# A change to a kernel

A Trainium2 kernel in raw Bass. Each change is traced through the code before it is run; then its result is given, and at the end why.

## The kernel

This version passes the check below. Parts that the changes do not touch are left out, as marked.

~~~python
from contextlib import ExitStack
import numpy as np
import concourse.bass as bass
from concourse import mybir
F32, I32, F16, BF16, U16 = mybir.dt.float32, mybir.dt.int32, mybir.dt.float16, mybir.dt.bfloat16, mybir.dt.uint16
ALU, ACT, AX = mybir.AluOpType, mybir.ActivationFunctionType, mybir.AxisListType
P = 128
D = 128
NODES, EDGES = 50000, 25000
GB = 4
BLOCK = P * GB
SLOT = 6
NB = -(-NODES // BLOCK)
# ... lines 14 to 16 left out
J = TURN * -(-EDGES // (P * TURN))
EPAD = P * J
TURNS = J // TURN
ROW = D + 4
# ... lines 21 to 23 left out
WS = 2
LOW = 256
HIGH = NPAD // LOW
# ... lines 27 to 31 left out
RING, HOTS = 8, 3
BANK_BIT, ROW_BITS, HALF_WORDS = 28, 15, 4
STEPB = 6
WORDS = STEPB + 2
STEPS = -(-(TILES + J - 1) // (HOTS * STEPB)) * HOTS * STEPB
BATCHES = STEPS // STEPB
# ... lines 38 to 47 left out
class Phase:
# ... lines 49 to 58 left out
    def sb(self, name, shape, dt=F32):
        return self.stack.enter_context(self.nc.sbuf_tensor(f"{self.name}_{name}", shape, dt))
    def ps(self, name, shape, dt=F32):
        return self.stack.enter_context(self.nc.psum_tensor(f"{self.name}_{name}", shape, dt))
    def sem(self, name):
        s = self.nc.alloc_semaphore(f"{self.name}_{name}")
        self.sems.append(s)
        return s
# ... lines 67 to 74 left out
    base, order = 0, False
def slot_sems(ph, name, slots=SLOT):
    sems = Slots(ph.sem(f"{name}{s}") for s in range(slots))
    if name in ph.freed_names:
        sems.base = 1
        ph.freed.append(sems)
    return sems
def order_sem(ph, name, per_turn=1):
# ... lines 83 to 85 left out
        sems.base = SLOT * per_turn
        ph.freed.append(sems)
    return sems
def done(engine, sems, turn, s, per_turn=1):
# ... lines 90 to 93 left out
def free(engine, sems, turn, s, per_turn=1):
# ... lines 95 to 100 left out
def bank_free(engine, sems, turn, s, per_turn=1, banks=1):
# ... lines 102 to 111 left out
def constants(nc, keep, stack):
    def sb(name, shape, dt=F32):
        return stack.enter_context(nc.sbuf_tensor(name, shape, dt))
    keep.ident, keep.ones = sb("ident", [P, P]), sb("ones", [P, P])
    keep.ident_h, keep.ones_h = sb("ident_h", [P, P], F16), sb("ones_h", [P, P], F16)
    keep.tri_h, keep.iota_h = sb("tri_h", [P, P], F16), sb("iota_h", [P, LOW], F16)
    keep.ones_b, keep.ident_b = sb("ones_b", [P, P], BF16), sb("ident_b", [P, P], BF16)
    keep.eps, keep.minus_half, keep.minus_one = (sb(n, [P, GB]) for n in ("eps", "minus_half", "minus_one"))
    keep.node_of, keep.from_one, keep.chunk_no = sb("node_of", [P, TILE]), sb("from_one", [P, STEPS]), sb("chunk_no", [P, 2])
    keep.node_no = sb("node_no", [P, 2])
# ... lines 122 to 157 left out
        pay = ph.sb("pay", [P, J, words])
        dig = ph.sb("dig", [P, J])
        key_i = ph.sb("key_i", [P, J], I32)
        onehot = ph.sb("onehot", [P, SLOTS, GC, digits], F16)
        digs = ph.sb("digs", [P, SLOTS, GC])
        place = ph.sb("place", [P, SLOTS, GC])
        place_i = ph.sb("place_i", [P, SLOTS, GC], I32)
        pay_s = ph.sb("pay_s", [P, SLOTS, GC, words])
        junk = ph.sb("junk", [P, 4, digits])
        hist = ph.sb("hist", [P, digits], F16)
        zero_h = ph.sb("zero_h", [P, P], F16)
        one_row = ph.sb("one_row", [P, digits])
        upto = ph.sb("upto", [P, digits])
        base = ph.sb("base", [P, digits])
        banks = ph.ps("banks", [P, 8, 512])
        hist_ps, total_ps, before_ps = (banks[:, i, :] for i in range(3))
        run_ps = [banks[:, 3 + q, :] for q in range(4)]
        loaded, digit_ready = ph.sem("loaded"), ph.sem("digit_ready")
        chain = ph.sem("chain")
        digs_ready, hot_ready, hot_used = ph.sem("digs_ready"), ph.sem("hot_ready"), ph.sem("hot_used")
        hist_done, hist_read = ph.sem("hist_done"), ph.sem("hist_read")
        sums_done, base_ready = ph.sem("sums_done"), ph.sem("base_ready")
        digs2_ready, hot2_ready = ph.sem("digs2_ready"), ph.sem("hot2_ready")
        run_ready, ranked = ph.sem("run_ready"), ph.sem("ranked")
        placed, go = ph.sem("placed"), ph.sem("go")
        scattered, written = slot_sems(ph, "scattered", SLOTS), slot_sems(ph, "written", SLOTS)
# ... lines 184 to 186 left out
            def _(sp):
                pass_on(sp, scattered, written)
            @block.scalar
            def _(act):
                ph.free_slots(act)
# ... lines 192 to 285 left out
        ends = ph.sb("ends", [P, 2, J], I32)
        ends_in = ph.sem("ends_in")
        n = 16 if attr is not None else 0
        @block.sync
        def _(sp):
            keys = (dst, src) if attr is not None else (src, dst)
            for i, a in enumerate(keys):
                sp.dma_start(ends[:, i, :], a.rearrange("(p j) -> p j", p=P)).then_inc(ends_in, 16)
            if attr is not None:
                sp.dma_start(pay[:, :, 2:2 + ATT_IN], attr.rearrange("(p j) a -> p j a", p=P)).then_inc(loaded, 16)
        @block.gpsimd
        def _(pool):
            pool.wait_ge(ends_in, 32)
            pool.tensor_copy(pay[:, :, 0], ends[:, 0, :]).then_inc(loaded, 1)
            pool.tensor_copy(pay[:, :, 1], ends[:, 1, :]).then_inc(loaded, 1)
# ... lines 301 to 303 left out
    def load(block, ph, pay, loaded):
        @block.sync
        def _(sp):
            sp.dma_start(pay[:, :, :], rows.rearrange("(p j) w -> p j w", p=P)).then_inc(loaded, 16)
        return 16
    return load
def linked(engine, sem):
    n = [0]
    def link(ins):
        n[0] += 1
        ins.then_inc(sem, 1)
        engine.wait_ge(sem, n[0])
    return link
class Edges:
    pass
def edge_tables(nc, keep, name, rows, words, stack, full):
    e = Edges()
    def sb(n, shape, dt=F32):
        return stack.enter_context(nc.sbuf_tensor(f"{name}_{n}", shape, dt))
# ... lines 323 to 328 left out
        e.key_i = sb("key_i", [P, J], I32)
# ... lines 330 to 333 left out
        e.same = [sb(f"same{t}", [P, 2, P]) for t in range(2)]
# ... lines 335 to 339 left out
        ph = more.enter_context(Phase(nc, name + "t"))
        pay, key = ph.sb("pay", [P, J, words]), ph.sb("key", [P, J])
        after, before = ph.sb("after", [P, 1]), ph.sb("before", [P, 1])
# ... lines 343 to 347 left out
        loaded, chain, preset = ph.sem("loaded"), ph.sem("chain"), ph.sem("preset")
# ... lines 349 to 351 left out
        def _(act):
            act.dma_start(pay[:, :, :], view).then_inc(loaded, 16)
            act.wait_ge(preset, 2)
            act.dma_start(after[0:P - 1, :], view[1:P, 0, 0:1]).then_inc(loaded, 16)
            act.dma_start(before[1:P, :], view[0:P - 1, J - 1, 0:1]).then_inc(loaded, 16)
# ... lines 357 to 403 left out
        def _(pe):
            pe.wait_ge(diag_ready, 2)
            pe.matmul(spread[:, :, :], keep.ones[:, :], diag[:, :, :], start=True, stop=True).then_inc(spread_done, 1)
# ... lines 407 to 442 left out
    cand, whole, ends = ph.sb("cand", [P, heads, 2, P]), ph.sb("whole", [P, heads]), ph.sb("ends", [P, 2, heads])
# ... lines 444 to 447 left out
        self.engine, self.sem, self.first, self.n = engine, sem, first, 0
# ... lines 449 to 455 left out
    bound, width = pool.to_reg(NPAD - 1), agg.shape[1]
# ... lines 457 to 468 left out
        weighed, added, summed = ph.sem("weighed"), ph.sem("added"), ph.sem("summed")
# ... lines 470 to 512 left out
            def _(pe):
                pe.wait_ge(summed, groups)
                pe.matmul(carry_ps[:, 0:D], e.carry[:, :], rows[:, J - 1, 0:D], start=True, stop=True).then_inc(carried, 1)
def edge_sum(nc, keep, name, e, agg, prepare):
    out_width = agg.shape[1]
    with Phase(nc, name, freed="written") as ph:
# ... lines 519 to 522 left out
        scattered, written = slot_sems(ph, "scattered", SLOTS), slot_sems(ph, "written", SLOTS)
        step, summed = ph.sem("step"), ph.sem("summed")
# ... lines 525 to 527 left out
            def _(act):
                ph.free_slots(act)
            @block.sync
            def _(sp):
                pass_on(sp, scattered, written)
# ... lines 533 to 572 left out
            def _(pe):
                pe.wait_ge(summed, TURNS * SLOTS)
                pe.matmul(carry_ps[:, 0:D], e.carry[:, :], msg[:, SLOTS - 1, GC - 1, 0:D], start=True, stop=True)\
                    .then_inc(carried, 1)
def walk_tables(nc, keep, name, rows, words, stack, kept=None, krel_rows=None):
# ... lines 578 to 581 left out
    def sb(n, shape, dt=F32):
        return (stack if kept is None else kept).enter_context(nc.sbuf_tensor(f"{name}_{n}", shape, dt))
    e.other_i, e.krel = sb("other_i", [P, J], I32), sb("krel", [P, STEPS])
    e.table, e.close = sb("table", [1, BATCHES, WORDS], I32), sb("close", [1, TILES], I32)
    def lay_out(ph, block, banks, banks_free):
        pay, key_i = ph.sb("pay", [EQ, TILE, words]), ph.sb("key_i", [EQ, TILE], I32)
        high_i, low_i = ph.sb("high_i", [EQ, TILE], I32), ph.sb("low_i", [EQ, TILE], I32)
        high, low = ph.sb("high", [EQ, TILE], BF16), ph.sb("low", [EQ, TILE], BF16)
        first, starts, seen = ph.sb("first", [EQ, 2]), ph.sb("starts", [EQ, 2]), ph.sb("seen", [EQ, 2])
        begun, opened = ph.sb("begun", [EQ, 2, STEPS], BF16), ph.sb("opened", [EQ, 2, TILES], BF16)
# ... lines 592 to 597 left out
        loaded, chain, marked, counted = ph.sem("loaded"), ph.sem("chain"), ph.sem("marked"), ph.sem("counted")
# ... lines 599 to 605 left out
        def load(engine):
            engine.dma_start(pay[:, :, :], rows.rearrange("(q r) w -> q r w", q=EQ)).then_inc(loaded, 16)
# ... lines 608 to 612 left out
        def _(act):
            act.wait_ge(turned, 1)
            act.activation(e.other_i[:, :].rearrange("p (q h) -> p h q", h=2), other_ps[:, :, 0:EQ], ACT.Copy)
            if krel_rows is not None:
# ... lines 617 to 620 left out
                for b, (_, n) in enumerate(STEP_BLOCKS):
                    act.activation(krel_b[0:n, b, :], krel_ps[0:n, b, :], ACT.Copy).then_inc(krel_copied, 1)
# ... lines 623 to 627 left out
        def _(dve):
# ... lines 629 to 654 left out
            flat = [a[:, :, :].rearrange("o b k -> o (b k)") for a in (chunk_i, tile_i)]
# ... lines 656 to 668 left out
            dve.sem_inc(related, 1)
        @block.tensor
        def _(pe):
# ... lines 672 to 683 left out
            for of, to in ((high, high_ps), (low, low_ps)):
                for h in range(2):
                    ins = pe.matmul(to[:, 0:STEPS], of[:, h * P:(h + 1) * P], chosen[:, h, :], start=h == 0, stop=h == 1)
            ins.then_inc(keyed, 1)
            if krel_rows is not None:
                for b, (first, n) in enumerate(STEP_BLOCKS):
# ... lines 690 to 694 left out
                for b, (first, n) in enumerate(STEP_BLOCKS):
                    ins = pe.transpose(krel_ps[0:n, b, :], e.krel[:, first:first + n], keep.ident[:, :])
                ins.then_inc(krel_turned, 1)
    if krel_rows is not None:
        return e, lambda block, more, banks, banks_free: lay_out(more.enter_context(Phase(nc, name + "w")), block, banks, banks_free)
    with Phase(nc, name + "w") as ph:
        banks = ph.ps("banks", [P, 8, 512])
        with nc.Block() as block:
            lay_out(ph, block, banks, lambda pe: None)
# ... lines 704 to 788 stand in the diff
        hot = ph.sb("hot", [P, HOTS, STEPB, TILE])
        ev = ph.sb("ev", [P, EV, 2, width])
        bank = ph.ps("bank", [P, RING * 512])
        got = [ph.sem(f"got{n}") for n in range(7)]
        ready, hot_ready, steps_done = ph.sem("ready"), ph.sem("hot_ready"), ph.sem("steps_done")
# ... lines 794 to 802 stand in the diff
                    pool.wait_ge(got[g % 7], 64 * (g // 7 + 1))
                    pool.sem_inc(ready, 1)
                for g in range(J // 4):
                    for c in range(4 * g, 4 * g + 4):
                        pool.indirect_dma_start(out=rows[:, c, 0:fetched], out_offset=None, in_=table,
                                                in_offset=bass.IndirectOffsetOnAxis(ap=e.other_i[:, c:c + 1], axis=0))\
                            .then_inc(got[g % 7], 16)
                    if g >= 2:
# ... lines 811 to 828 stand in the diff
                    ins = pe.matmul(bank[:, k * 512:k * 512 + 2 * width], keep.ident_h[:, :],
# ... lines 830 to 858 stand in the diff
                act.wait_ge(cleared, 1)
                for k in range(RING - 1):
                    start.begin(act, 0, k, tile_bank(k), False).then_inc(begun, 1)
                act.sem_inc(steps_done, HOTS * STEPB)
                def tiles(turn, last):
                    for k in range(LAST_TILES if last else TILE_TURN):
                        if k % 4 == 0:
                            _, v = nc.values_load_multi_w_load_instructions(
                                e.close[0:1, bass.ds(turn * TILE_TURN + k, 4)], engines=[mybir.EngineType.Activation], min_val=0,
                                max_val=(1 << 31) - 1, skip_runtime_bounds_check_because="walk_tables counts steps")
                        act.wait_ge(stored[k % EV], turn * (16 * TILE_TURN // EV) + 16 * (k // EV + 1))
                        act.wait_ge(steps_done, v[k % 4] & 511)
                        start.take(act, k, ev[:, k % EV, :, :], tile_bank(k)).then_inc(taken, 1)
                        act.wait_ge(taken, turn * TILE_TURN + k + 1)
                        start.begin(act, turn, k + RING - 1, tile_bank(k + RING - 1), last).then_inc(begun, 1)
                with act.Fori(0, TILE_TURNS) as turn:
                    tiles(turn, False)
# ... lines 876 to 881 stand in the diff
                    for k in range(LAST_TILES if last else TILE_TURN):
                        sp.wait_ge(taken, turn * TILE_TURN + k + 2)
                        sp.dma_start(tile_rows(out, turn, k), ev[:, k % EV, :, :]).then_inc(stored[k % EV], 16)
                        if not last or k + FED < LAST_TILES:
                            start.load(sp, turn, k + FED)
                with sp.Fori(0, TILE_TURNS) as turn:
                    tiles(turn, False)
                tiles(TILE_TURNS, True)
                for k in range(EV):
                    sp.wait_ge(stored[k], 16 * (TILES // EV + 1))
class FromZero:
    def __init__(self, width):
        self.width = width
    def memory(self, ph):
        self.zeros, self.zeroed = ph.sb("zeros", [P, 2, self.width]), ph.sem("zeroed")
# ... lines 897 to 899 left out
    def load(self, sp, turn, k):
        pass
# ... lines 902 to 906 left out
class FromRows:
    def __init__(self, own):
        self.own = own
    def memory(self, ph):
        self.fed = ph.sb("fed", [P, FED, 2, ROW])
        self.loaded = [ph.sem(f"loaded{n}") for n in range(FED)]
    def prepare(self, dve, rows):
        pass
    def load(self, sp, turn, k):
        sp.dma_start(self.fed[:, k % FED, :, :], tile_rows(self.own, turn, k)).then_inc(self.loaded[k % FED], 16)
# ... lines 917 to 934 left out
class PrepareGatv2:
    steps = (HEADS - 1) * GC
    def __init__(self, keep, xt, wl, bl_parts, alpha):
        self.keep, self.xt, self.wl, self.bl_parts, self.alpha = keep, xt, wl, bl_parts, alpha
    def start(self, block, ph, msg, cleared, written):
# ... lines 940 to 944 left out
        def _(act):
            def copy(turn, c):
                if c % GC == 0:
                    s = c // GC
                    after(act, self.xl_ready, turn, c, GC + 1, TURN)
                    act.activation(xg[:, s % 2].rearrange("p k n -> p (k n)"),
                                   self.xt[:, bass.ds((turn * TURN + c) * P, GC * P)], ACT.Copy).then_inc(copied, 1)
# ... lines 952 to 975 left out
    def __call__(self, dve, turn, s, msg, count, add_before):
        ready = [0] * GC
        def head(k, h):
            c = s * GC + k
            part, weight = self.xl_ps[k][:, h * D:(h + 1) * D], self.alpha[:, h, bass.ds(turn * TURN + c, 1)]
            if h == 1:
                dve.wait_ge(self.first_head, turn * TURN + c + 1)
            else:
                count.wait(ready[k])
            ready[k] = count(dve.scalar_tensor_tensor(msg[:, s, k, 0:D], part, weight, msg[:, s, k, 0:D],
                                                      ALU.mult, ALU.add))
        for k in range(0, GC, 2):
# ... lines 988 to 993 left out
            count.wait(ready[pair[-1]])
            dve.sem_inc(self.used, len(pair))
# ... lines 996 to 1004 left out
        self.engine, self.sem, self.first, self.per_turn, self.n = engine, sem, turn * per_turn, per_turn, 0
# ... lines 1006 to 1022 left out
def norm_sums(dve, aside, r, stats, mv, done):
    for g in range(GB):
        ins = dve.bn_stats(stats[:, g, :], r[:, g, :])
    aside(ins)
    aside.wait()
    dve.sem_inc(aside.sem, 1)
    aside.n += 1
    for g in range(GB):
        ins = dve.bn_aggr(mv[:, g, :], stats[:, g, :])
# ... lines 1032 to 1048 left out
        ins = act.activation(out[:, g, 0:D], r[:, g, :], ACT.Identity, bias=shift[:, g:g + 1], scale=rstd[:, g:g + 1])
# ... lines 1050 to 1052 left out
        ins = dve.tensor_scalar(out[:, g, 0:D], r[:, g, :], mv[:, g, 0:1], rstd[:, g:g + 1], ALU.subtract, ALU.mult)
# ... lines 1054 to 1059 left out
def pipeline(engine, *stages, per_turn=SLOT, total=NB, written_out=False):
    most = max(lag for lag, _ in stages)
    first = most // per_turn + 1
    def steps(turn, peeled):
# ... lines 1064 to 1067 left out
    for turn in range(first):
        steps(turn, True)
    if written_out:
        for turn in range(first, total // per_turn):
# ... lines 1072 to 1075 left out
    for turn in range(total // per_turn, -(-(total + most) // per_turn)):
        steps(turn, True)
def node_sage(nc, keep, x_turned, agg, w, bias, y1, by_source):
    with Phase(nc, "n0", freed="turned added stored y_ready x1_ready sums_ready meaned inverted") as ph:
# ... lines 1080 to 1082 left out
        shift, q, part = ph.sb("shift", [P, SLOT, GB]), ph.sb("q", [P, SLOT, 2, GB]), ph.sb("part", [P, SLOT, GB])
# ... lines 1084 to 1092 left out
        chain, parts_split, parts_in = ph.sem("chain"), ph.sem("parts_split"), ph.sem("parts_in")
# ... lines 1094 to 1096 left out
        turned, moved, y_ready, x1_ready, steps = (
            slot_sems(ph, "turned"), slot_sems(ph, "moved"), slot_sems(ph, "y_ready"), slot_sems(ph, "x1_ready"), ph.sem("steps"))
# ... lines 1099 to 1102 left out
        with nc.Block() as block:
            @block.sync
            def _(sp):
                sp.dma_start(wa[:, :], w[0:D, :]).then_inc(weights, 16)
                sp.dma_start(wb[:, :], w[D:2 * D, :]).then_inc(weights, 16)
                sp.dma_start(b[:, :], bias.unsqueeze(0)).then_inc(weights, 16)
# ... lines 1109 to 1112 left out
                def load(turn, s, used):
                    sp.wait_ge(turned[s], used)
                    sp.dma_start(ag[:, s], block_rows(agg, turn, s)).then_inc(ag_in[s], 16)
                    sp.wait_ge(y_ready[s], used)
                    sp.dma_start(xt[:, s], block_turned(x_turned, turn, s)).then_inc(x_in[s], 16)
                every_block(sp, load)
            @block.gpsimd
            def _(pool):
                pool.wait_ge(cleared, 2)
                def degree(turn, s):
# ... lines 1123 to 1129 left out
                    st(pool.tensor_tensor(part[:, s, :], q[:, s, 0, :], ninths[:, :], ALU.mult))
                    st.wait()
                    pool.tensor_tensor(part[:, s, :], part[:, s, :], keep.ones[:, 0:GB], ALU.add).then_inc(mixed[s], 1)
                def factor(turn, s):
                    done(pool, mixed, turn, s)
                    free(pool, stored, turn, s, 16)
                    pool.tensor_tensor(o[:, s, :, D + 1], part[:, s, :], q[:, s, 0, :], ALU.mult).then_inc(added[s], 1)
# ... lines 1137 to 1149 stand in the diff
                pe.wait_ge(w_ready, 1)
                pe.wait_ge(parts_in, 16 * 3 * GB)
                def turn_over(turn, s):
                    done(pe, meaned, turn, s)
                    bank_free(pe, moved, turn, s, 1, BANKS)
                    for g in range(GB):
                        ins = pe.transpose(at_ps[s % BANKS][:, g, :], ag[:, s, g, 0:D], keep.ident[:, :])
                    ins.then_inc(turned[s], 1)
                def product(turn, s):
# ... lines 1159 to 1161 left out
                    pe.matmul(y_ps[s % YBANKS][:, :, :], keep.ones_b[0:3, :], bias_parts[:, :, :], start=True, stop=False, skip_group_check=True)
                    for g in range(GB):
                        pe.matmul(y_ps[s % YBANKS][:, g, :], xt[:, s, g, :], wa[:, :], start=False, stop=False, skip_group_check=True)
                        ins = pe.matmul(y_ps[s % YBANKS][:, g, :], at[:, s, g, :], wb[:, :], start=False, stop=g == GB - 1,
                                        skip_group_check=True)
# ... lines 1167 to 1169 left out
            def _(act):
                ph.free_slots(act)
                act.wait_ge(cleared, 2)
                def apply(turn, s):
# ... lines 1174 to 1177 left out
                    act.activation(o[:, s, :, D + 2], rq[:, s, 0, :], ACT.Copy, scale=81.0).then_inc(inverted[s], 1)
# ... lines 1179 to 1186 left out
                def move(turn, s):
                    done(act, turned, turn, s)
                    free(act, y_ready, turn, s)
                    act.activation(at[:, s], at_ps[s % BANKS][:, :, :], ACT.Copy).then_inc(moved[s], 1)
# ... lines 1191 to 1194 left out
            def _(dve):
# ... lines 1196 to 1202 left out
                dve.sem_inc(parts_split, 1)
                dve.sem_inc(w_ready, 1)
                def sums(turn, s):
# ... lines 1206 to 1211 left out
                    dve.sem_inc(steps, 1)
# ... lines 1213 to 1236 left out
def node_gcn(nc, keep, y1, agg, w, beta, x2, beside):
    with Phase(nc, "n1", freed="xp_ready turned y_ready sums_ready stored out_ready") as ph:
# ... lines 1239 to 1247 left out
        weights, chain, w_ready, w_turned, w_made = (ph.sem(n) for n in ("weights", "chain", "w_ready", "w_turned", "w_made"))
# ... lines 1249 to 1251 left out
        sums_ready, rstd_ready, pool_step, steps = slot_sems(ph, "sums_ready"), slot_sems(ph, "rstd_ready"), ph.sem("pool_step"), ph.sem("steps")
        more = ph.stack.enter_context(ExitStack())
        with nc.Block() as block:
            rest = beside(block, more)
            @block.sync
            def _(sp):
                for to, of in zip((w1, w2), w):
                    sp.dma_start(to[:, :], of).then_inc(weights, 16)
                def load(turn, s, used):
                    sp.wait_ge(sums_ready[s], used)
                    sp.dma_start(ys[:, s], block_rows(y1, turn, s)).then_inc(y_in[s], 16)
                    sp.wait_ge(xp_ready[s], used)
                    sp.dma_start(ag[:, s], block_rows(agg, turn, s)).then_inc(ag_in[s], 16)
                every_block(sp, load)
# ... lines 1266 to 1277 left out
            def _(pe):
# ... lines 1279 to 1289 left out
                def product(turn, s):
# ... lines 1291 to 1293 left out
                    for g in range(GB):
                        ins = pe.matmul(y_ps[s % YBANKS][:, g, :], xt[:, s, g, :], wm[:, :], start=False, stop=g == GB - 1,
                                        skip_group_check=True)
# ... lines 1297 to 1359 left out
ATT_PARTS = ((0, 0), (0, 1), (0, 2), (1, 0), (1, 1), (2, 0))
PARTS_IN = len(ATT_PARTS) * ATT_IN + 3
def gatv2_weights(nc, keep, stack, w, edges, att):
    g = Keep()
    def sb(name, shape, dt=F32):
        return stack.enter_context(nc.sbuf_tensor(f"gat2_{name}", shape, dt))
    g.wl, g.wr, g.att = sb("wl", [P, HD]), sb("wr", [P, HD]), sb("att", [P, HD])
    g.edge, g.bl_parts = sb("edge", [PARTS_IN, HD], BF16), sb("bl_parts", [3, HD], BF16)
    def lay_out(block, more):
        ph = more.enter_context(Phase(nc, "g2w"))
        both, conv = ph.sb("both", [1, 3, HD]), ph.sb("conv", [1, D])
        part, bias_part = ([ph.sb(f"{n}{i}", [1, HD], BF16) for i in range(3)] for n in ("part", "bias_part"))
        we, we_rest = ph.sb("we", [ATT_IN, HD]), ph.sb("we_rest", [ATT_IN, HD])
        we_part = [ph.sb(f"we_part{i}", [ATT_IN, HD], BF16) for i in range(3)]
        loaded, chain, summed, edge_in, spread = (ph.sem("loaded"), ph.sem("chain"), ph.sem("summed"), ph.sem("edge_in"),
                                                 ph.sem("spread"))
        @block.sync
        def _(sp):
            sp.dma_start(both[0:1, 0, :], w["bl"].unsqueeze(0)).then_inc(loaded, 16)
            sp.dma_start(both[0:1, 1, :], w["br"].unsqueeze(0)).then_inc(loaded, 16)
            sp.dma_start(we[:, :], w["We"]).then_inc(loaded, 16)
            sp.dma_start(conv[:, :], w["conv_bias"].unsqueeze(0)).then_inc(loaded, 16)
            sp.dma_start(g.wl[:, :], w["Wl"]).then_inc(edge_in, 16)
            sp.dma_start(g.wr[:, :], w["Wr"]).then_inc(edge_in, 16)
            sp.dma_start(g.att[:, :], w["att"].rearrange("h d -> (h d)").partition_broadcast(P)).then_inc(edge_in, 16)
            sp.dma_start(att[:, :, :], edges.rearrange("(p j) w -> p j w", p=P)[:, :, 2:WD]).then_inc(edge_in, 16)
# ... lines 1386 to 1428 left out
        no_edges, biased, begun = ph.sb("no_edges", [P, GB, D]), ph.sem("biased"), ph.sem("begun")
        with nc.Block() as block:
            @block.sync
            def _(sp):
                for k in range(GB):
                    sp.dma_start(no_edges[:, k, :], conv_bias.partition_broadcast(P)).then_inc(biased, 16)
                sp.wait_ge(biased, 16 * GB)
                with sp.Fori(0, NB) as b:
                    sp.dma_start(agg.rearrange("(b p g) d -> b p g d", p=P, g=GB)[bass.ds(b, 1)].squeeze(0), no_edges[:, :, :])\
                        .then_inc(begun, 16)
                sp.wait_ge(begun, 16 * NB)
# ... lines 1440 to 1524 left out
def softmax(nc, keep, e, heads, logits, out, name, make_logits=None, top=None, total=None):
# ... lines 1526 to 1528 left out
        chain, ready, done = ph.sem("chain"), ph.sem("ready"), ph.sem("done")
# ... lines 1530 to 1547 left out
            def _(act):
                act.wait_ge(ready, 1)
                act.activation(out, logits, ACT.Exp).then_inc(done, 1)
            @block.tensor
            def _(pe):
                for n in range(2):
                    spread_ends(pe, keep, heads, mem[1], mem[5], mem[6], mem[7], 2 * heads * (n + 1))
def gatv2_edges(nc, keep, e, g, w, x, agg):
    with ExitStack() as stack:
        xt = stack.enter_context(nc.sbuf_tensor("xt_kept", [P, J * P], F32))
        logits = stack.enter_context(nc.sbuf_tensor("logits", [P, HEADS, J], F32))
        alpha = stack.enter_context(nc.sbuf_tensor("alpha", [P, HEADS, J], F32))
# ... lines 1560 to 1562 left out
def gat_edges(nc, keep, name, e, on_dst, krel_rows, h, a_nodes, a_edges, agg):
    with ExitStack() as stack:
        def sb(n, shape):
            return stack.enter_context(nc.sbuf_tensor(f"{name}_{n}", shape, F32))
# ... lines 1567 to 1570 left out
            krel = ph.sb("krel", [P, SLICES_IN, SLICE * P], BF16)
            hot = ph.sb("hot", [P, 2, 2, SLICE * P], BF16)
            found, turned = ph.sb("found", [P, GAT_HEADS, STEPS]), ph.sb("turned", [P, GAT_HEADS, len(STEP_BLOCKS), P])
            ordered = ph.sb("ordered", [EQ, GAT_HEADS, 2, P])
            banks = ph.ps("banks", [P, 8, 512])
            got = [ph.sem(f"got{n}") for n in range(7)]
            loaded, node_ready, split, parts_ready = (ph.sem(n) for n in ("loaded", "node_ready", "split", "parts_ready"))
            krel_in, hot_ready, hot_used = [ph.sem(f"krel_in{n}") for n in range(SLICES_IN)], ph.sem("hot_ready"), ph.sem("hot_used")
# ... lines 1579 to 1676 left out
                def _(act):
                    act.wait_ge(turn_ready, 1)
                    for a in range(GAT_HEADS):
                        for b, (_, n) in enumerate(STEP_BLOCKS):
                            act.activation(turned[0:n, a, b, :], banks[0:n, 5 + a, b * P:(b + 1) * P], ACT.Copy).then_inc(moved, 1)
                    act.wait_ge(summed, 1)
                    act.activation(ordered[:, :, :, :].rearrange("q a h r -> q (a h r)"), banks[0:EQ, 7, :], ACT.Copy).then_inc(in_order, 1)
# ... lines 1684 to 1746 left out
                def load(turn, s):
                    free(sp, residual, turn, s)
                    sp.dma_start(xs[:, s], block_rows(x2, turn, s)).then_inc(x_in[s], 16)
                    sp.dma_start(ag[:, s], block_rows(agg, turn, s)).then_inc(ag_in[s], 16)
# ... lines 1751 to 1919 left out
    def load(self, sp, turn, s, used, h, agg):
        sp.wait_ge(self.u_ready[s], used)
        sp.dma_start(self.hs[:, s], block_rows(h, turn, s)).then_inc(self.h_in[s], 16)
        sp.dma_start(self.ag[:, s], block_rows(agg, turn, s)).then_inc(self.ag_in[s], 16)
# ... lines 1924 to 1998 left out
                def load(turn, s, used):
                    sp.wait_ge(turned[s], used)
                    sp.wait_ge(added[s], used)
                    sp.dma_start(xs[:, s], block_rows(x3, turn, s)).then_inc(x_in[s], 16)
                    a.load(sp, turn, s, used, h3, agg)
# ... lines 2004 to 2273 left out
                def _(act):
                    act.wait_ge(ready, 1)
                    act.activation(exps[:, :, :], vals[:, :, :], ACT.Exp).then_inc(raised, 1)
                    act.wait_ge(turned, 1)
                    for i in range(GAT_HEADS):
                        act.activation(by_half(share[:, i, :]), turned_share(i), ACT.Copy)
# ... lines 2280 to 2290 left out
                def _(sp):
                    sp.wait_ge(out_ready, 1)
                    sp.dma_start(shares_edges.rearrange("a (p j) -> p a j", p=P), out[:, :, :]).then_inc(stored, 16)
                    sp.wait_ge(stored, 16)
                    sp.dma_start(back[:, :, :], shares_edges.rearrange("a (q r) -> q a r", q=EQ)).then_inc(loaded, 16)
# ... lines 2296 to 2327 left out
            def _(pool):
                for i in range(STEPS):
                    if i % STEPB == 0:
                        pool.wait_ge(steps_done, i + STEPB)
                    ins = pool.tensor_scalar(hot[:, i // STEPB % HOTS, i % STEPB, :], keep.node_of[:, :], e.krel[:, i:i + 1], None,
                                             ALU.is_equal)
                    if i % STEPB == STEPB - 1:
                        ins.then_inc(hot_ready, 1)
# ... lines 2336 to 2364 left out
                def load(turn, s):
                    upto(sp, owned, turn, s, SLOT)
                    sp.dma_start(rows_of(hs, s), pair_rows(h4, turn, s)).then_inc(h_in[s % SLOT], 16)
                    upto(sp, begun, turn, s, SLOT, 2)
                    sp.dma_start(rows_of(ss, s), pair_rows(s4, turn, s)).then_inc(s_in[s % SLOT], 16)
# ... lines 2370 to 2454 left out
            def _(sp):
                sp.dma_start(key[:, :], view).then_inc(loaded, 16)
                sp.dma_start(raw[:, :, :], attr.rearrange("(p j) a -> p j a", p=P)).then_inc(attr_in, 16)
                sp.dma_start(ends[:, :], src.rearrange("(p j) -> p j", p=P)).then_inc(ends_in, 16)
                sp.wait_ge(preset, 1)
                sp.dma_start(after_i[0:P - 1, :], view[1:P, 0:1]).then_inc(loaded, 16)
# ... lines 2461 to 2471 left out
            def _(pe):
                pe.wait_ge(counted, 1)
                pe.matmul(total_ps[:, :], keep.ones[:, :], count[:, :], start=True, stop=True).then_inc(summed, 1)
            @block.gpsimd
            def _(pool):
                pool.wait_ge(loaded, 32)
                pool.wait_ge(ends_in, 16)
                pool.tensor_copy(pay[:, :, 0], key[:, :]).then_inc(laid, 1)
                pool.tensor_copy(pay[:, :, 1], ends[:, :]).then_inc(laid, 1)
            @block.scalar
            def _(act):
                act.wait_ge(attr_in, 16)
                act.activation(pay[:, :, 2:WD], raw[:, :, :], ACT.Copy).then_inc(laid, 1)
                act.wait_ge(laid, 3)
                act.dma_start(target.rearrange("(p j) w -> p j w", p=P), pay[:, :, :]).then_inc(stored, 16)
                act.wait_ge(stored, 16)
# ... lines 2488 to 2564 left out
~~~

## The check

Each version is built for the chip and then run in the instruction-level simulator with its race detector on. The run must end, and the outputs must be finite and agree with the reference within bounds. A version can fail by a data race, a semaphore race, a deadlock, NaN or inf, wrong values, a read of memory that it has not written, or a refusal by the build. The simulator fills memory that was never written with NaN and refuses most reads of bytes that still belong to an earlier tile. The race detector takes semaphore waits and drains, with what follows from them, as order. Queue order serves between TensorE's matmuls and transposes, except in the row-tile case below; on another engine it does not order a compute instruction's write after an earlier compute instruction's read, whatever the distance. It also counts as data races, when nothing orders them, two engines on one PSUM bank and 32-partition quadrant, reads included; two matmuls from different row tiles of one tiling mode into one bank and quadrant; and two Pool instructions in which different Q7 cores both read or both write the same 16 partitions, the cores being counted from each operand's start partition. A wait on an engine's compute instruction covers its earlier compute instructions. Most reads of SBUF or PSUM bytes last written under another tensor's name are refused, padding included.

## Change 1, to the kernel above

~~~diff
--- before.py
+++ after.py
@@ -704,85 +704,74 @@
     return e
 def tile_rows(a, turn, k):
     return a.rearrange("(b p h) d -> b p h d", p=P, h=2)[bass.ds(turn * TILE_TURN + k, 1)].squeeze(0)
-EARLY = 0
 FEW = 7
-assert HIGH == J and J % FEW == 0
+BASE_TURN, BASE_BATCH = 10, 32
+assert HIGH == J and J % FEW == 0 and J // FEW < BASE_TURN * HOTS <= BASE_BATCH and BASE_BATCH + J // FEW < BATCHES
 class BySource:
     def __init__(self, nc, stack, src, dst, target):
         self.ends, self.target = (src, dst), target
         self.pay = stack.enter_context(nc.sbuf_tensor("by_src_pay", [P, J, WS], F32))
         self.place_i = stack.enter_context(nc.sbuf_tensor("by_src_place_i", [P, J], I32))
-    def rank(self, nc, keep, ph, block, banks):
-        digits, pay = HIGH, self.pay
-        ends = ph.sb("ends", [P, WS, J], I32)
-        beside, key_i = ph.sb("beside", [P, digits + J], F16), ph.sb("key_i", [P, J], I32)
-        same, earlier = ph.sb("same", [P, FEW, digits + J], F16), ph.sb("earlier", [P, FEW, FEW], F16)
-        base_of, before_it = ph.sb("base_of", [P, FEW, digits]), ph.sb("before_it", [P, J])
-        hist, hist_h, base = ph.sb("hist", [P, digits]), ph.sb("hist_h", [P, digits], F16), ph.sb("base", [P, digits])
-        one_row, total, place = ph.sb("one_row", [P, digits]), ph.sb("total", [P, digits]), ph.sb("place", [P, J])
-        total_ps, before_ps = (banks[:, i, :] for i in range(2))
-        ends_in, loaded, chain = (ph.sem(n) for n in ("ends_in", "loaded", "chain"))
-        hist_ready, sums_done, sums_read, self.placed = (ph.sem(n) for n in ("hist_ready", "sums_done", "sums_read", "placed"))
-        self.scattered, self.loaded = [ph.sem(f"scattered{n}") for n in range(7)], loaded
-        dig = beside[:, digits:digits + J]
-        @block.sync
-        def _(sp):
-            for i, a in enumerate(self.ends):
-                sp.dma_start(ends[:, i, :], a.rearrange("(p j) -> p j", p=P)).then_inc(ends_in, 16)
-        @block.scalar
-        def _(act):
-            act.wait_ge(ends_in, 16 * WS)
-            for i in range(WS):
-                act.activation(pay[:, :, i], ends[:, i, :], ACT.Copy).then_inc(loaded, 1)
-        @block.vector
-        def _(dve):
-            link = linked(dve, chain)
-            dve.memset(one_row[:, :], 1.0)
-            dve.tensor_tensor(earlier[:, :, :], keep.iota_h[:, 0:FEW].unsqueeze(1).broadcast_to([P, FEW, FEW]),
-                              keep.iota_h[:, 0:FEW].unsqueeze(2).broadcast_to([P, FEW, FEW]), ALU.is_lt)
-            dve.tensor_copy(beside[:, 0:digits], keep.iota_h[:, 0:digits])
-            dve.wait_ge(ends_in, 16 * WS)
-            link(dve.tensor_scalar(key_i[:, :], ends[:, 0, :], LOW.bit_length() - 1, None, ALU.logical_shift_right))
-            link(dve.tensor_copy(dig, key_i[:, :]))
-            for d in range(0, digits, FEW):
-                link(dve.tensor_tensor(same[:, :, 0:J], dig.unsqueeze(1).broadcast_to([P, FEW, J]),
-                                       beside[:, d:d + FEW].unsqueeze(2).broadcast_to([P, FEW, J]), ALU.is_equal))
-                link(dve.tensor_reduce(hist[:, d:d + FEW], same[:, :, 0:J], AX.X, ALU.add))
-            dve.tensor_copy(hist_h[:, :], hist[:, :]).then_inc(hist_ready, 1)
-            dve.wait_ge(sums_done, 1)
-            link(dve.tensor_tensor_scan(total[:, :], one_row[:, :], total_ps[:, 0:digits], 0.0, ALU.mult, ALU.add))
-            link(dve.tensor_tensor(base[:, :], total[:, :], total_ps[:, 0:digits], ALU.subtract))
-            link(dve.tensor_tensor(base[:, :], base[:, :], before_ps[:, 0:digits], ALU.add))
-            dve.sem_inc(sums_read, 1)
-            for c in range(0, J, FEW):
-                wide = digits + c + FEW
-                link(dve.tensor_tensor(same[:, :, 0:wide], beside[:, 0:wide].unsqueeze(1).broadcast_to([P, FEW, wide]),
-                                       dig[:, c:c + FEW].unsqueeze(2).broadcast_to([P, FEW, wide]), ALU.is_equal))
-                dve.tensor_tensor(base_of[:, :, :], same[:, :, 0:digits], base[:, :].unsqueeze(1).broadcast_to([P, FEW, digits]), ALU.mult)
-                link(dve.tensor_tensor(same[:, :, wide - FEW:wide], same[:, :, wide - FEW:wide], earlier[:, :, :], ALU.mult))
-                dve.tensor_reduce(place[:, c:c + FEW], base_of[:, :, :], AX.X, ALU.add)
-                link(dve.tensor_reduce(before_it[:, c:c + FEW], same[:, :, digits:wide], AX.X, ALU.add))
-            link(dve.tensor_tensor(place[:, :], place[:, :], before_it[:, :], ALU.add))
-            dve.tensor_copy(self.place_i[:, :], place[:, :]).then_inc(self.placed, 1)
-        @block.tensor
-        def _(pe):
-            pe.wait_ge(hist_ready, 1)
-            pe.matmul(total_ps[:, 0:digits], keep.ones_h[:, :], hist_h[:, :], start=True, stop=True)
-            pe.matmul(before_ps[:, 0:digits], keep.tri_h[:, :], hist_h[:, :], start=True, stop=True).then_inc(sums_done, 1)
-            pe.wait_ge(sums_read, 1)
+    def memory(self, keep, ph, total_ps, before_ps):
+        digits = HIGH
+        self.keep, self.total_ps, self.before_ps = keep, total_ps, before_ps
+        self.edges_in = ph.sb("ends", [P, WS, J], I32)
+        self.beside, self.key_i = ph.sb("beside", [P, digits + J], F16), ph.sb("key_i", [P, J], I32)
+        self.same, self.earlier = ph.sb("same", [P, FEW, digits + J], F16), ph.sb("earlier", [P, FEW, FEW], F16)
+        self.base_of, self.before_it = ph.sb("base_of", [P, FEW, digits]), ph.sb("before_it", [P, J])
+        self.hist, self.hist_h, self.base = ph.sb("hist", [P, digits]), ph.sb("hist_h", [P, digits], F16), ph.sb("base", [P, digits])
+        self.one_row, self.total, self.place = ph.sb("one_row", [P, digits]), ph.sb("total", [P, digits]), ph.sb("place", [P, J])
+        self.ends_in, self.loaded, self.chain = (ph.sem(n) for n in ("ends_in", "loaded", "chain"))
+        self.hist_ready, self.sums_done, self.placed = (ph.sem(n) for n in ("hist_ready", "sums_done", "placed"))
+        self.dig = self.beside[:, digits:digits + J]
+    def load(self, sp):
+        for i, a in enumerate(self.ends):
+            sp.dma_start(self.edges_in[:, i, :], a.rearrange("(p j) -> p j", p=P)).then_inc(self.ends_in, 16)
+    def keep_ends(self, act):
+        act.wait_ge(self.ends_in, 16 * WS)
+        for i in range(WS):
+            act.activation(self.pay[:, :, i], self.edges_in[:, i, :], ACT.Copy).then_inc(self.loaded, 1)
+    def find_digits(self, dve):
+        digits, keep = HIGH, self.keep
+        self.link = linked(dve, self.chain)
+        dve.memset(self.one_row[:, :], 1.0)
+        dve.tensor_tensor(self.earlier[:, :, :], keep.iota_h[:, 0:FEW].unsqueeze(1).broadcast_to([P, FEW, FEW]),
+                          keep.iota_h[:, 0:FEW].unsqueeze(2).broadcast_to([P, FEW, FEW]), ALU.is_lt)
+        dve.tensor_copy(self.beside[:, 0:digits], keep.iota_h[:, 0:digits])
+        dve.wait_ge(self.ends_in, 16 * WS)
+        self.link(dve.tensor_scalar(self.key_i[:, :], self.edges_in[:, 0, :], LOW.bit_length() - 1, None, ALU.logical_shift_right))
+        self.link(dve.tensor_copy(self.dig, self.key_i[:, :]))
+    def count_digits(self, dve, d):
+        same = self.same
+        self.link(dve.tensor_tensor(same[:, :, 0:J], self.dig.unsqueeze(1).broadcast_to([P, FEW, J]),
+                                    self.beside[:, d:d + FEW].unsqueeze(2).broadcast_to([P, FEW, J]), ALU.is_equal))
+        self.link(dve.tensor_reduce(self.hist[:, d:d + FEW], same[:, :, 0:J], AX.X, ALU.add))
+        if d + FEW == HIGH:
+            dve.tensor_copy(self.hist_h[:, :], self.hist[:, :]).then_inc(self.hist_ready, 1)
+    def sum_counts(self, pe):
+        digits, keep = HIGH, self.keep
+        pe.wait_ge(self.hist_ready, 1)
+        pe.matmul(self.total_ps, keep.ones_h[:, :], self.hist_h[:, :], start=True, stop=True)
+        pe.matmul(self.before_ps, keep.tri_h[:, :], self.hist_h[:, :], start=True, stop=True).then_inc(self.sums_done, 1)
+    def find_base(self, dve):
+        dve.wait_ge(self.sums_done, 1)
+        self.link(dve.tensor_tensor_scan(self.total[:, :], self.one_row[:, :], self.total_ps, 0.0, ALU.mult, ALU.add))
+        self.link(dve.tensor_tensor(self.base[:, :], self.total[:, :], self.total_ps, ALU.subtract))
+        self.link(dve.tensor_tensor(self.base[:, :], self.base[:, :], self.before_ps, ALU.add))
+    def find_places(self, dve, c):
+        digits, same, wide = HIGH, self.same, HIGH + c + FEW
+        self.link(dve.tensor_tensor(same[:, :, 0:wide], self.beside[:, 0:wide].unsqueeze(1).broadcast_to([P, FEW, wide]),
+                                    self.dig[:, c:c + FEW].unsqueeze(2).broadcast_to([P, FEW, wide]), ALU.is_equal))
+        dve.tensor_tensor(self.base_of[:, :, :], same[:, :, 0:digits], self.base[:, :].unsqueeze(1).broadcast_to([P, FEW, digits]), ALU.mult)
+        self.link(dve.tensor_tensor(same[:, :, wide - FEW:wide], same[:, :, wide - FEW:wide], self.earlier[:, :, :], ALU.mult))
+        dve.tensor_reduce(self.place[:, c:c + FEW], self.base_of[:, :, :], AX.X, ALU.add)
+        self.link(dve.tensor_reduce(self.before_it[:, c:c + FEW], same[:, :, digits:wide], AX.X, ALU.add))
+    def keep_places(self, dve):
+        self.link(dve.tensor_tensor(self.place[:, :], self.place[:, :], self.before_it[:, :], ALU.add))
+        dve.tensor_copy(self.place_i[:, :], self.place[:, :]).then_inc(self.placed, 1)
     def scatter(self, pool, c, landed):
         return pool.indirect_dma_start(out=self.target, out_offset=bass.IndirectOffsetOnAxis(ap=self.place_i[:, c:c + 1], axis=0),
                                        in_=self.pay[:, c, :], in_offset=None).then_inc(landed, 16)
-    def scatter_early(self, pool):
-        pool.wait_ge(self.loaded, WS)
-        pool.wait_ge(self.placed, 1)
-        for c in range(EARLY):
-            self.scatter(pool, c, self.scattered[c // 4 % 7])
-            if c % 4 == 3 and c >= 11:
-                g = c // 4 - 2
-                pool.wait_ge(self.scattered[g % 7], 64 * (g // 7 + 1))
-        for g in range(max(EARLY // 4 - 2, 0), EARLY // 4):
-            pool.wait_ge(self.scattered[g % 7], 64 * (g // 7 + 1))
 def walk(nc, keep, name, e, rows, table, summed, out, start, by_source=None):
     width, fetched = out.shape[1], table.shape[1]
     with Phase(nc, name) as ph:
@@ -794,9 +783,10 @@
         begun, taken, cleared = ph.sem("begun"), ph.sem("taken"), ph.sem("cleared")
         stored = [ph.sem(f"stored{k}") for k in range(EV)]
         start.memory(ph)
+        if by_source is not None:
+            beside = 2 * width
+            by_source.memory(keep, ph, bank[:, beside:beside + HIGH], bank[:, 512 + beside:512 + beside + HIGH])
         with nc.Block() as block:
-            if by_source is not None:
-                by_source.rank(nc, keep, ph, block, bank[:, :].rearrange("p (b w) -> p b w", b=RING))
             @block.gpsimd
             def _(pool):
                 def landed(g):
@@ -811,18 +801,30 @@
                         landed(g - 2)
                 landed(J // 4 - 2)
                 landed(J // 4 - 1)
-                if by_source is not None:
-                    by_source.scatter_early(pool)
             @block.vector
             def _(dve):
                 start.prepare(dve, rows)
-                with dve.Fori(0, BATCHES // HOTS) as turn:
-                    for s in range(HOTS):
-                        dve.wait_ge(steps_done, turn * (HOTS * STEPB) + (s + 1) * STEPB)
-                        for k in range(STEPB):
-                            ins = dve.tensor_scalar(hot[:, s, k, :], keep.node_of[:, :],
-                                                    e.krel[:, bass.ds(turn * (HOTS * STEPB) + s * STEPB + k, 1)], None, ALU.is_equal)
-                        ins.then_inc(hot_ready, 1)
+                def make_hots(turn, s):
+                    dve.wait_ge(steps_done, turn * (HOTS * STEPB) + (s + 1) * STEPB)
+                    for k in range(STEPB):
+                        ins = dve.tensor_scalar(hot[:, s, k, :], keep.node_of[:, :],
+                                                e.krel[:, bass.ds(turn * (HOTS * STEPB) + s * STEPB + k, 1)], None, ALU.is_equal)
+                    ins.then_inc(hot_ready, 1)
+                if by_source is None:
+                    with dve.Fori(0, BATCHES // HOTS) as turn:
+                        for s in range(HOTS):
+                            make_hots(turn, s)
+                    return
+                by_source.find_digits(dve)
+                for b in range(BATCHES):
+                    make_hots(b // HOTS, b % HOTS)
+                    if b < J // FEW:
+                        by_source.count_digits(dve, b * FEW)
+                    if b == BASE_BATCH:
+                        by_source.find_base(dve)
+                    if 0 < b - BASE_BATCH <= J // FEW:
+                        by_source.find_places(dve, (b - BASE_BATCH - 1) * FEW)
+                by_source.keep_places(dve)
             @block.tensor
             def _(pe):
                 for k in range(RING):
@@ -830,29 +832,40 @@
                                     keep.iota_h[:, 0:1].broadcast_to([P, 2 * width]), start=True, stop=True)
                 ins.then_inc(cleared, 1)
                 flat, flat_rows = e.table[:, :, :].rearrange("o b w -> o (b w)"), rows[:, :, :].rearrange("p j w -> p (j w)")
-                with pe.Fori(0, BATCHES // HOTS) as turn:
+                def add_steps(turn, s):
+                    why = "walk_tables counts steps, chunks and tiles"
+                    word = []
+                    for part in range(0, WORDS, HALF_WORDS):
+                        word += nc.values_load_multi_w_load_instructions(
+                            flat[0:1, bass.ds(turn * (HOTS * WORDS) + s * WORDS + part, HALF_WORDS)],
+                            engines=[mybir.EngineType.PE], min_val=0, max_val=(1 << 31) - 1,
+                            skip_runtime_bounds_check_because=why)[1]
+                    pe.wait_ge(hot_ready, turn * HOTS + s + 1)
+                    pe.wait_ge(ready, word[STEPB] & 255)
+                    pe.wait_ge(begun, word[STEPB + 1] & 255)
+                    for k in range(STEPB):
+                        row = nc.s_assert_within(word[k] % (1 << ROW_BITS), 0, (J - 1) * ROW, skip_runtime_bounds_check_because=why)
+                        to = nc.s_assert_within(word[k] >> (BANK_BIT - 9), 0, (RING - 1) * 512, skip_runtime_bounds_check_because=why)
+                        for h in range(2):
+                            ins = pe.matmul(bank[:, bass.ds(to + h * width, summed)], hot[:, s, k, h * P:(h + 1) * P],
+                                            flat_rows[:, bass.ds(row, summed)], start=False, stop=False, skip_group_check=True)
+                        ins.then_inc(steps_done, 1)
+                first = 0
+                if by_source is not None:
+                    first = BASE_TURN
+                    with pe.Fori(0, first) as turn:
+                        for s in range(HOTS):
+                            add_steps(turn, s)
+                    by_source.sum_counts(pe)
+                with pe.Fori(first, BATCHES // HOTS) as turn:
                     for s in range(HOTS):
-                        why = "walk_tables counts steps, chunks and tiles"
-                        word = []
-                        for part in range(0, WORDS, HALF_WORDS):
-                            word += nc.values_load_multi_w_load_instructions(
-                                flat[0:1, bass.ds(turn * (HOTS * WORDS) + s * WORDS + part, HALF_WORDS)],
-                                engines=[mybir.EngineType.PE], min_val=0, max_val=(1 << 31) - 1,
-                                skip_runtime_bounds_check_because=why)[1]
-                        pe.wait_ge(hot_ready, turn * HOTS + s + 1)
-                        pe.wait_ge(ready, word[STEPB] & 255)
-                        pe.wait_ge(begun, word[STEPB + 1] & 255)
-                        for k in range(STEPB):
-                            row = nc.s_assert_within(word[k] % (1 << ROW_BITS), 0, (J - 1) * ROW, skip_runtime_bounds_check_because=why)
-                            to = nc.s_assert_within(word[k] >> (BANK_BIT - 9), 0, (RING - 1) * 512, skip_runtime_bounds_check_because=why)
-                            for h in range(2):
-                                ins = pe.matmul(bank[:, bass.ds(to + h * width, summed)], hot[:, s, k, h * P:(h + 1) * P],
-                                                flat_rows[:, bass.ds(row, summed)], start=False, stop=False, skip_group_check=True)
-                            ins.then_inc(steps_done, 1)
+                        add_steps(turn, s)
             @block.scalar
             def _(act):
                 def tile_bank(k):
                     return bank[:, k % RING * 512:k % RING * 512 + 2 * width].rearrange("p (h d) -> p h d", h=2)
+                if by_source is not None:
+                    by_source.keep_ends(act)
                 for k in range(EV):
                     act.sem_inc(stored[k], 16)
                 act.sem_inc(taken, 1)
@@ -876,6 +889,8 @@
                 tiles(TILE_TURNS, True)
             @block.sync
             def _(sp):
+                if by_source is not None:
+                    by_source.load(sp)
                 for k in range(FED):
                     start.load(sp, 0, k)
                 def tiles(turn, last):
@@ -1137,13 +1152,13 @@
                 def sort(turn, s):
                     for i in range(2):
                         k = (turn * SLOT + s) * 2 + i
-                        c = k + EARLY
+                        c = k
                         if k >= 8 and c - 8 < J:
                             pool.wait_ge(sorted_in[k % 8], 16 * (k // 8))
                         if c < J:
                             by_source.scatter(pool, c, sorted_in[k % 8])
                 pipeline(pool, (0, degree), (4, factor), (0, sort), written_out=True)
-                for k in range(NB * 2, J - EARLY + 8):
+                for k in range(NB * 2, J + 8):
                     pool.wait_ge(sorted_in[k % 8], 16 * (k // 8))
             @block.tensor
             def _(pe):
~~~

### Trace

1. The diff, hunk by hunk.
 - `BySource`: `EARLY` goes and `BASE_TURN, BASE_BATCH = 10, 32` come. `rank` is split into methods; `sums_read`, `scattered` and `scatter_early` go. `total_ps` and `before_ps` become arguments.
 - `walk` set-up: `by_source.memory(...)` receives `bank[:, beside:beside + HIGH]` and `bank[:, 512 + beside:512 + beside + HIGH]`, with `beside = 2 * width`.
 - Pool: the call to `scatter_early` goes.
 - Vector: `make_hots` is interleaved with `count_digits`, `find_base` and `find_places`.
 - Tensor: `add_steps`, with `sum_counts` between turns 0 to 9 and turn 10 onward.
 - Scalar: `keep_ends` comes first. Sync: `by_source.load` comes first.
 - `node_sage`: `c = k`, and the tail runs to `J + 8`.

2. Sizes. `HIGH == J` and `LOW = 256`. With 25000 edges and P = 128, J = 196 gives EPAD = 25088, and NPAD = 50176. A tile in `tile_rows` holds 2 × 128 rows, so TILES = 196. TILES + J - 1 = 391, rounded up to multiples of 18, gives STEPS = 396 and BATCHES = 66. J // FEW = 28. The new assert reads 28 < 30 <= 32 and 60 < 66, which holds.

3. Does the interleaving deadlock? ACT first gives `steps_done` 18, so `make_hots` for batch b needs 6(b + 1) - 18 steps from PE. Batch 27 needs 150, that is batches 0 to 24 done; their hots exist. `count_digits` with d = 189 then makes `hist_h` and `hist_ready` 1. PE finishes batch 29 and waits for it: DVE is able to reach batch 27 without `sums_done`. Batch 32 needs 180 steps, which is batches 0 to 29, after which `sum_counts` runs and `sums_done` comes. Batch 33 needs 186, and the hots of batches 30 to 32 were ready before `find_base`. No cycle appears on these lines.

4. DVE scratch. `one_row`, `earlier` and `beside` are written before the first `link`, whose wait on a later instruction covers them. In `find_places`, `base_of` is written and then a linked multiply is waited for before `dve.tensor_reduce(self.place...)`. That reduce is itself covered by the following link before `base_of` is rewritten. `same` is rewritten only after the linked reduce. `hist_h` is copied after the linked reduce, and the last pass ends at column 196. `pay` and `edges_in` are read after `ends_in` reaches 32. These close.

5. Removed waits. `scatter_early` waited for `loaded` and `placed`; with it gone, the scatters are in `node_sage`, in a later `Block`. With EARLY 0 that loop had scattered nothing, so `c = k` and `J + 8` leave the index unchanged. The other removed wait is `pe.wait_ge(sums_read, 1)`, which had kept the bank clears behind DVE's reads of the sums. That removal needs the next steps.

6. Who uses banks 0 and 1 when `sum_counts` runs? `tile_bank(k)` is `bank[:, k % RING * 512:...]` with RING = 8, so tile k lives in bank k % 8, bank 0 and bank 1 included. The sums occupy columns 2 * width onward of those same two banks. Columns are disjoint, but the check counts a conflict by bank and 32-partition quadrant, and all operands span 128 partitions.

7. First trips: at the start PE clears all eight banks, then ACT begins tiles 0 to 6. Each `take` of tile k waits for the steps that close it, and then `start.begin` seeds tile k + 7. PE's steps wait for `begun`. So ACT and PE are ordered bank by bank only through those counts.

8. Middle trip: after batch 29, PE has done 180 of about 391 steps. With roughly two steps a tile, the tile is around 90; the exact number depends on the drawn edges. Is ACT held away from banks 0 and 1 by then? PE has waited until `begun` covers about tile 90, which implies takes through about tile 83. The takes of 84 to 89 and the begins of 91 to 97 are not behind that wait. They include take 88 and begin 96 (bank 0), and take 89 and begin 97 (bank 1). `sum_counts` waits only for `hist_ready`, then writes banks 0 and 1. A window of about seven tiles over eight banks touches these two banks for nearly any tile number. Nothing printed orders ACT's accesses with these matmuls.

9. Is DVE's read ordered? `find_base` waits for `sums_done`, so it follows the two matmuls. But PE continues at once into turn 10. `hot_ready` already counts batches 30 to 32 before `find_base` reads. Those are steps 180 to 197, about nine tiles, so bank 0 or 1 is expected among the `to` values. PE's wait for batch 33's hots is the first that follows the DVE reads. During the three linked reads of `self.total_ps` and `self.before_ps`, PE may write bank 0 or 1, and ACT may take from or begin in them. No semaphore joins those accesses to `find_base`; the removed `sums_read` has no replacement.

10. Does the clear damage values too? `pe.matmul(self.total_ps, ..., start=True, stop=True)` has `first_mm` set. The Trainium skill on PSUM says this clears the written bits over the whole 2 KiB bank in each quadrant written, not just the named columns. A tile in bank 0 or 1 that is partly summed, or seeded by ACT with non-zero rows, has its next `start=False` matmul overwrite rather than add. A zero seed with no steps yet loses nothing. So this fault depends on which tile is open and on `start`, whose begin lines are left out.

11. Operands: `total_ps` is read by DVE from PSUM as one PSUM input per instruction (the scan's other input is SBUF), which the rules allow. For width near 132 the columns 264 to 459 fit one bank; the call's width itself is left out. The matmul output is 196 fp32 columns in one bank.

12. Weighing. The unordered accesses of steps 8 and 9 put ACT, PE and DVE together on banks 0 and 1. The same page calls two engines on one bank and quadrant a collision, reads included, and the check reports it as a data race. It comes at the middle of the walk, before any output is compared. The cleared bits are a second fault that would give wrong sums. The forecast is a PSUM data race, with wrong values as the runner-up.

Verdict before the run: it fails with a data race (chance of passing: 4 in 100).

### Result

The version failed with a data race.

~~~text
PsumBankConflict: PSUM bank conflict (core 0): PE WRITE(e0_bank) and the earlier Activation READ(e0_bank) both use PSUM bank 0, partitions 0-31, and nothing orders them: the earlier instruction is Activation instruction #205 and engine PE is only synchronized with Activation instructions through #196.
Prior Instruction I-4710 : ACT Activation wait:S[e0_steps_done]>=R[Activation_tmp_4707] out=[dt.float32@e0_ev_set:[[1056, 128], [1, 264]]] in=[dt.float32@e0_bank_set:[[4096, 128], [1, 264]], 0, 1, 0] func=ActivationFunctionType.Copy  update:S[e0_taken]++1
Current Instruction I-4058 :  PE Matmult wait:S[e0_hist_ready]>=1 out=[dt.float32@e0_bank_set+264:[[4096, 128], [1, 196]]] in=[dt.float16@e0_hist_h_set:[[196, 128], [1, 196]], dt.float16@ones_h_set:[[128, 128], [1, 128]]] start_tensor_calc=True stop_tensor_calc=True tile_size=(128, 128) tile_position=(0, 0) 
~~~

## Trying a fix

Steps 8 to 10 found it. `sum_counts` waits only for `e0_hist_ready`, while Activation #205 takes from bank 0 and PE is ordered through #196. A repair needs ACT quiet by the closed-tile count, `sums_read` back before turn 10, and no `first_mm`.

~~~diff
--- before.py
+++ after.py
@@ -724,4 +724,5 @@
         self.ends_in, self.loaded, self.chain = (ph.sem(n) for n in ("ends_in", "loaded", "chain"))
         self.hist_ready, self.sums_done, self.placed = (ph.sem(n) for n in ("hist_ready", "sums_done", "placed"))
+        self.sums_read, self.begun_then = ph.sem("sums_read"), ph.sb("begun_then", [1, 1], I32)
         self.dig = self.beside[:, digits:digits + J]
     def load(self, sp):
@@ -732,7 +733,13 @@
         for i in range(WS):
             act.activation(self.pay[:, :, i], self.edges_in[:, i, :], ACT.Copy).then_inc(self.loaded, 1)
-    def find_digits(self, dve):
+    def find_digits(self, dve, close):
         digits, keep = HIGH, self.keep
         self.link = linked(dve, self.chain)
+        closed, closed_i, most = self.place[0:1, 0:TILES], self.key_i[0:1, 0:TILES], (BASE_TURN + 1) * HOTS * STEPB
+        self.link(dve.tensor_scalar(closed_i, close[0:1, 0:TILES], 511, None, ALU.bitwise_and))
+        self.link(dve.tensor_copy(closed, closed_i))
+        self.link(dve.tensor_scalar(closed, closed, float(most + 1), None, ALU.is_lt))
+        self.link(dve.tensor_reduce(self.hist[0:1, 0:1], closed, AX.X, ALU.add))
+        self.link(dve.tensor_scalar(self.begun_then[0:1, 0:1], self.hist[0:1, 0:1], float(RING - 1), None, ALU.add))
         dve.memset(self.one_row[:, :], 1.0)
         dve.tensor_tensor(self.earlier[:, :, :], keep.iota_h[:, 0:FEW].unsqueeze(1).broadcast_to([P, FEW, FEW]),
@@ -749,9 +756,15 @@
         if d + FEW == HIGH:
             dve.tensor_copy(self.hist_h[:, :], self.hist[:, :]).then_inc(self.hist_ready, 1)
-    def sum_counts(self, pe):
+    def sum_counts(self, nc, pe, begun):
         digits, keep = HIGH, self.keep
         pe.wait_ge(self.hist_ready, 1)
-        pe.matmul(self.total_ps, keep.ones_h[:, :], self.hist_h[:, :], start=True, stop=True)
-        pe.matmul(self.before_ps, keep.tri_h[:, :], self.hist_h[:, :], start=True, stop=True).then_inc(self.sums_done, 1)
+        _, v = nc.values_load_multi_w_load_instructions(
+            self.begun_then[0:1, 0:1], engines=[mybir.EngineType.PE], min_val=0, max_val=(1 << 31) - 1,
+            skip_runtime_bounds_check_because="find_digits counts closed tiles")
+        pe.wait_ge(begun, v[0] & 255)
+        pe.matmul(self.total_ps, keep.ones_h[:, :], self.hist_h[:, :], start=False, stop=False, skip_group_check=True)
+        pe.matmul(self.before_ps, keep.tri_h[:, :], self.hist_h[:, :], start=False, stop=False, skip_group_check=True)\
+            .then_inc(self.sums_done, 1)
+        pe.wait_ge(self.sums_read, 1)
     def find_base(self, dve):
         dve.wait_ge(self.sums_done, 1)
@@ -759,4 +772,5 @@
         self.link(dve.tensor_tensor(self.base[:, :], self.total[:, :], self.total_ps, ALU.subtract))
         self.link(dve.tensor_tensor(self.base[:, :], self.base[:, :], self.before_ps, ALU.add))
+        dve.sem_inc(self.sums_read, 1)
     def find_places(self, dve, c):
         digits, same, wide = HIGH, self.same, HIGH + c + FEW
@@ -816,5 +830,5 @@
                             make_hots(turn, s)
                     return
-                by_source.find_digits(dve)
+                by_source.find_digits(dve, e.close)
                 for b in range(BATCHES):
                     make_hots(b // HOTS, b % HOTS)
@@ -857,5 +871,5 @@
                         for s in range(HOTS):
                             add_steps(turn, s)
-                    by_source.sum_counts(pe)
+                    by_source.sum_counts(nc, pe, begun)
                 with pe.Fori(first, BATCHES // HOTS) as turn:
                     for s in range(HOTS):
~~~

At the pause `steps_done` stands at 198. ACT can take exactly the tiles whose `close` is at most 198, so `begun` stops at that count plus 7. PE waits for it, and turn 10 waits for `sums_read`. The opening clears leave the sums' columns with clear bits, so `start=False` overwrites there. Batch 32 needs only 180 steps, so no cycle appears. The risks are the build's acceptance of the one-word load and the mask, and the left-out `begin` code. Chance of passing: 73 in 100.

The patched version passed the check.

The run confirms that the waits for `begun` and `sums_read` satisfy the check; the patched version was not run on a chip. It cures the fault and keeps the counting and the places inside the walk. PE gives up overlap: it pauses until ACT is quiet on all eight banks, though two matter, and until DVE has read. That `close` never falls from tile to tile rests on left-out lines. `start=False` was not tested alone.

## Why change 1 failed

The deciding rule is in the check and on the Trainium skill's PSUM page: two engines are kept apart by bank and 32-partition quadrant, so disjoint columns do not help.

Before the change `rank` laid out its two matmuls ahead of the clearing ones. ACT begins only after `act.wait_ge(cleared, 1)`, so no take or begin could precede the sums, and `pe.wait_ge(sums_read, 1)` held the clears until DVE had read them.

A chip would be harmed where the accesses overlap: the page reports `PSUM_COLLISION` and mostly wrong read data. The failing version was not run on a chip.

The trace in hindsight. The forecast was right. Step 8 decided it, on the premise of step 6.

Step 8 has one miscount: "begins of 91 to 97". `start.begin` uses `k + RING - 1`, so take 89 leads to begin 96, and begin 97 follows take 90. Bank 0's take 88 and begin 96 stand. Its tile number was an admitted estimate. Step 4 also says that `pay` is read after `ends_in` reaches 32; `keep_ends` writes `pay` there and reads `edges_in`, which changes nothing in the outcome.

The 264 in the message confirms the width 132 that step 11 supposed. Step 9's DVE reads are not named in the message. Step 10's cleared bits rested on left-out begin lines, and no run showed whether they spoil a sum in the failing version. The patched version avoids them: its sums run with `start=False` in columns whose bits the opening clears left clear.

To carry over. When one-off matmuls are moved from before a pipelined loop into its middle and placed in spare columns of banks the loop rotates through, check by bank and quadrant that semaphores order them against every other engine's reads and writes there.
